# A change to a kernel

A Trainium2 kernel in raw Bass. Each change is traced through the code before it is run; then its result is given, and at the end why.

## The inputs

The reference program's inputs, by name, type and shape:

~~~text
L0_attn_hidden_states: float32 [4, 256, 512]
L0_attn_Wqkv: float32 [512, 544]
L0_attn_Wo: float32 [512, 512]
L0_ffn_qweight_gu: uint32 [64, 2752]
L0_ffn_qzeros_gu: uint32 [4, 344]
L0_ffn_scales_gu: float32 [4, 2752]
L0_ffn_g_idx_gu: int32 [512]
L0_ffn_qweight_down: uint32 [172, 512]
L0_ffn_qzeros_down: uint32 [10, 64]
L0_ffn_scales_down: float32 [10, 512]
L0_ffn_g_idx_down: int32 [1376]
~~~

## The kernel

This version passes the check below. Parts that the changes do not touch are left out, as marked.

~~~python
from contextlib import ExitStack
import numpy as np
import concourse.bass as bass
from concourse import mybir
F32 = mybir.dt.float32
F32R = mybir.dt.float32r
BF16 = mybir.dt.bfloat16
I32 = mybir.dt.int32
U32 = mybir.dt.uint32
ALU = mybir.AluOpType
ACT = mybir.ActivationFunctionType
AX_X = mybir.AxisListType.X
P = 128
EPS = 1e-5
def alibi_slopes(n):
    cp2 = 2 ** int(np.floor(np.log2(n)))
    base = 2.0 ** (-2.0 ** (-(np.log2(cp2) - 3)))
    return [float(np.float32(v)) for v in base ** np.arange(1, n + 1, dtype=np.float64)]
class Steps:
    def __init__(self, eng, sem, base=0):
        self.eng, self.sem, self.base, self.n = eng, sem, base, 0
    def did(self, ins):
        ins.then_inc(self.sem, 1)
        self.n += 1
    def wait(self):
        self.eng.wait_ge(self.sem, self.base + self.n)
def macaron_block(nc, x_in, w_qkv, w_o, qw_gu, qz_gu, sc_gu, gi_gu, qw_d, qz_d, sc_d, gi_d, out):
    B, S, D = x_in.shape
    T = B * S
    HD = (w_qkv.shape[1] - D) // 2
    NH = D // HD
    F = qw_d.shape[0] * 8
    G_GU, G_D = sc_gu.shape[0], sc_d.shape[0]
    TT = T // P
    KT = D // P
    NJ = (F + P - 1) // P
    HALF = 4 * P
    NHALF = T // HALF
    JA = 3
    FA, FB = JA * P, F - JA * P
    NG = NH // 4
    SLOPES = alibi_slopes(NH)
    RC = 2 * F + D
    KC = D + F
    EARLY = 2 * P
    assert (D, HD, S, TT % 4, NHALF) == (512, 16, 2 * P, 0, 2)
    def jw(j):
        return min(P, F - j * P)
    x_tiles = x_in.rearrange("b (t p) d -> (b t) p d", p=P)
    out_tiles = out.rearrange("b (t p) d -> (b t) p d", p=P)
    spill = nc.dram_tensor("gate_up_tail", (P, 2 * KT * 2 * FB), F32, kind="Internal").ap()
    at = [(nc.sbuf_base + 31) // 32 * 32]
    def place(name, shape, dt, size):
        t = nc.alloc_sbuf_tensor_at(name, shape, dt, offset=at[0])
        n = int(np.prod(shape[1:])) * size
        at[0] += (n + 31) // 32 * 32
        return t
# ... lines 58 to 75 left out
    dq_at = at[0]
    table = place("table", [P, RC], BF16, 2)
    onehot = place("onehot", [P, KC], BF16, 2)
    raw = place("raw", [P, 4, 512], I32, 4)
# ... lines 80 to 88 left out
    sraw = place("sraw", [P, RC], F32, 4)
    zint = place("zint", [P, RC], I32, 4)
    zraw = place("zraw", [P, RC // 8], I32, 4)
    gint = place("gint", [P, KC], I32, 4)
    gflt = place("gflt", [P, KC], F32, 4)
    assert at[0] <= top
    at[0] = dq_at
# ... lines 96 to 110 left out
    inv16 = place("inv16", [P, 2, 8, HD], F32, 4)
    assert at[0] <= top, (at[0], top)
    assert top <= nc.sbuf_usable_end, (top, nc.sbuf_usable_end)
    ctx = ExitStack()
    with ctx:
        bank = [ctx.enter_context(nc.psum_tensor(f"bank{n}", [P, 512], F32)) for n in range(8)]
        acc = bank[0:4]
        gate_ps, up_ps, z_ps, s_ps = bank[4], bank[5], bank[6], bank[7]
        def sem(name):
            return ctx.enter_context(nc.semaphore(name))
        x_in_s = [sem(f"x_loaded{n}") for n in range(5)]
        z_in = sem("zeros_loaded")
        gi_in = sem("groups_loaded")
        sa_in = sem("scales_early_loaded")
        sb_in = sem("scales_rest_loaded")
        raw_in = [sem(f"raw_loaded{n}") for n in range(4)]
        aw_in = sem("attn_weights_loaded")
        zeroed = sem("load_buffers_zeroed")
        zeroed_a = sem("early_scales_zeroed")
        consts = sem("consts_ready")
        rows_ok = sem("row_numbers_ready")
        pool_step = sem("pool_step")
        dve_step = sem("dve_step")
        z_unpacked = sem("zeros_unpacked")
        z_tab = sem("zeros_in_table")
        s_early = sem("early_scales_in_table")
        s_conv = sem("scale_part_converted")
        s_sub = sem("scale_rest_computed")
        oh_gu = sem("onehot_gate_up_ready")
        oh_d = sem("onehot_down_ready")
# ... lines 141 to 182 left out
        NC = 3 * NJ
        LAST = NG * B - 1
        early_gu = slice(0, EARLY)
        strips = vp[:, :, :, :].rearrange("p b k (h n) -> p b k h n", n=64 + HD)
        def tile_no(kind, s, t):
            return {"ffn": 4 * s + t + (8 if s >= 2 else 0), "attn": 8 + 2 * s + t}[kind]
        def chunk(c):
            if c < 2:
                return 0, c
            if c == NC - 1:
                return NJ - 1, 2
            j, kind = divmod(c - 2, 3)
            return (j, 2) if kind == 2 else (j + 1, kind)
        chunk_no = {chunk(c): c for c in range(NC)}
        def w_gu(part, kt, gu, j):
            if j < JA:
                return w_a[:, part, kt, gu, j * P:(j + 1) * P]
            return w_b[:, part, kt, gu, (j - JA) * P:(j - JA) * P + jw(j)]
        def dq_dst(part, c):
            j, kind = chunk(c)
            if kind == 2:
                return w_d[0:jw(j), part, j, :]
            if j < JA:
                return w_a[:, part, 2 * kind:2 * kind + 2, :, j * P:(j + 1) * P]
            return w_b[:, part, 2 * kind:2 * kind + 2, :, (j - JA) * P:(j - JA) * P + jw(j)]
        def chunk_of(buf, c):
            j, kind = chunk(c)
            if kind == 2:
                return buf[0:jw(j), 0:D]
            return buf[:, 0:4 * jw(j)].rearrange("p (k g n) -> p k g n", k=2, g=2)
        def gu_cols(t, cols):
            return t[:, 0:2 * F].rearrange("p (g n) -> p g n", g=2)[:, :, cols]
        @block.sync
        def _(sp):
            def load_raw(c):
                j, kind = chunk(c)
                if c >= 4:
                    sp.wait_ge(dq_mul, c - 3)
                if kind == 2:
                    src = bass.AP(qw_d.tensor, j * (P // 8) * D, [[D, jw(j) // 8], [0, 8], [1, D]])
                    sp.dma_start(raw[0:jw(j), c % 4, :], src).then_inc(raw_in[c % 4], 16)
                    return
                for k in range(2):
                    for g in range(2):
                        row0 = (2 * kind + k) * (P // 8)
                        src = bass.AP(qw_gu.tensor, row0 * 2 * F + g * F + j * P,
                                      [[2 * F, P // 8], [0, 8], [1, jw(j)]])
                        n = (2 * k + g) * jw(j)
                        sp.dma_start(raw[:, c % 4, n:n + jw(j)], src).then_inc(raw_in[c % 4], 16)
            for t in range(4):
                sp.dma_start(x[:, t, :], x_tiles[t]).then_inc(x_in_s[t], 16)
            sp.dma_start(gint[:, D:KC], bass.AP(gi_d.tensor, 0, [[0, P], [1, F]])).then_inc(gi_in, 16)
            for c in range(3):
                load_raw(c)
            for t in range(4, TT):
                sp.dma_start(x[:, t, :], x_tiles[t]).then_inc(x_in_s[4], 16)
            for c in range(3, NC):
                load_raw(c)
            sp.wait_ge(w_lo, NC)
            qkv_rows = w_qkv.rearrange("(k p) n -> p k n", p=P)
            sp.dma_start(wqkv[:, :, 0:D], qkv_rows[:, :, 0:D]).then_inc(aw_in, 16)
            sp.dma_start(wqkv[:, :, D + 8 * HD:D + 9 * HD], qkv_rows[:, :, D + HD:D + 2 * HD])\
                .then_inc(aw_in, 16)
            for k in range(KT):
                src = qkv_rows[:, k, D:D + HD].unsqueeze(1).to_broadcast([P, 8, HD])
                sp.dma_start(wqkv[:, k, D:D + 8 * HD].rearrange("p (c n) -> p c n", c=8), src)\
                    .then_inc(aw_in, 16)
            sp.dma_start(wo[:, :, :], w_o.rearrange("(k p) n -> p k n", p=P)).then_inc(aw_in, 16)
            tail = w_b[:, :, :, :, :].bitcast(F32).rearrange("p a k g n -> p (a k g n)")
            sp.dma_start(spill, tail).then_inc(spilled, 16)
            sp.wait_ge(spilled, 16)
            sp.wait_ge(a_pv, LAST + 1)
            sp.wait_ge(a_norm, LAST + 1)
            sp.dma_start(tail, spill).then_inc(refilled, 16)
            sp.wait_ge(refilled, 16)
            for t in range(TT):
                sp.wait_ge(x_upd, TT + t + 1)
                sp.dma_start(out_tiles[t], x[:, t, :]).then_inc(stored, 16)
            sp.wait_ge(stored, 16 * TT)
        @block.gpsimd
        def _(pool):
            st = Steps(pool, pool_step)
            st.did(nc.gpsimd.iota(pid[:, 0:1], [[0, 1]], base=0, channel_multiplier=1))
            nc.gpsimd.memset(zraw[:, :], 0).then_inc(zeroed, 1)
            nc.gpsimd.memset(gu_cols(sraw, slice(EARLY, F)), 0.0).then_inc(zeroed, 1)
            st.did(nc.gpsimd.memset(ident[:, :], 0.0))
            st.did(nc.gpsimd.iota(dist[:, 0, :], [[1, P]], base=0, channel_multiplier=-1,
                                  allow_small_or_imprecise_dtypes=True))
            st.did(nc.gpsimd.iota(dist[:, 1:3, :], [[P, 2], [1, P]], base=-P, channel_multiplier=-1,
                                  allow_small_or_imprecise_dtypes=True))
            st.wait()
            nc.gpsimd.affine_select(out=ident[:, :], in_=ident[:, :], compare_op=ALU.not_equal, fill=1.0,
                                    base=0, pattern=[[-1, P]], channel_multiplier=1).then_inc(consts, 1)
            for n in (0, 2):
                nc.gpsimd.affine_select(out=dist[:, n, :], in_=dist[:, n, :], compare_op=ALU.is_ge,
                                        fill=-1e33, base=0, pattern=[[-1, P]],
                                        channel_multiplier=1).then_inc(consts, 1)
            pool.wait_ge(gi_in, 32)
            pool.wait_ge(rows_ok, 1)
            gi, gf = gint[:, D:KC], gflt[:, D:KC]
            st.did(nc.gpsimd.tensor_scalar(gf.bitcast(I32), gi, 0.0, float(G_D), ALU.is_lt, ALU.mult))
            st.wait()
            st.did(nc.gpsimd.tensor_tensor(gi, gf.bitcast(I32), gi, ALU.add))
            st.wait()
            st.did(nc.gpsimd.tensor_scalar(gf, gi, float(G_D - 1), 0.0, ALU.min, ALU.max))
            st.wait()
            nc.gpsimd.tensor_scalar(onehot[:, D:KC], gf, row32[:, :], None, ALU.is_equal).then_inc(oh_d, 1)
            for c in range(NC):
                pool.wait_ge(w_hi, c + 1)
                nc.gpsimd.tensor_tensor(dq_dst(1, c), chunk_of(wf[:, c % 2, :], c),
                                        dq_dst(0, c).bitcast(F32), ALU.subtract).then_inc(w_lo, 1)
            pool.wait_ge(spilled, 16)
            pool.wait_ge(up_ok, 2 * NJ)
            nc.gpsimd.memset(vp[:, :, :, :], 0.0).then_inc(vp_set, 1)
        @block.scalar
        def _(act):
            act.dma_start(gint[:, 0:D], bass.AP(gi_gu.tensor, 0, [[0, P], [1, D]])).then_inc(gi_in, 16)
            act.wait_ge(zeroed, 1)
            act.dma_start(zraw[96:96 + G_GU, 0:F // 4], qz_gu).then_inc(z_in, 16)
            act.dma_start(zraw[96:96 + G_D, F // 4:RC // 8], qz_d).then_inc(z_in, 16)
            act.wait_ge(zeroed_a, 2)
            gu3 = sc_gu.rearrange("r (g n) -> r g n", g=2)
            for r in range(3):
                act.dma_start(gu_cols(sraw[32 * r:32 * r + G_GU, :], early_gu), gu3[:, :, early_gu])\
                    .then_inc(sa_in, 16)
                act.dma_start(sraw[32 * r:32 * r + G_D, 2 * F:RC], sc_d).then_inc(sa_in, 16)
            act.wait_ge(zeroed, 2)
            for r in range(3):
                act.dma_start(gu_cols(sraw[32 * r:32 * r + G_GU, :], slice(EARLY, F)),
                              gu3[:, :, EARLY:F]).then_inc(sb_in, 16)
            act.wait_ge(z_unpacked, 8)
            nc.scalar.copy(gu_cols(table[96:128, :], early_gu), gu_cols(zint[96:128, :], early_gu))\
                .then_inc(z_tab, 1)
            nc.scalar.copy(table[96:128, 2 * F:RC], zint[96:128, 2 * F:RC]).then_inc(z_tab, 1)
            def xt_high(s, t):
                act.wait_ge(tr_ok, tile_no("ffn", s, t) + 1)
                src = bank[6 + t % 2][:, :].rearrange("p (k n) -> p k n", k=KT)
                nc.scalar.copy(xt[:, 0, :, t * P:(t + 1) * P], src).then_inc(xt_hi, 1)
            def dq_high(c):
                act.wait_ge(dq_mul, c + 1)
                nc.scalar.copy(dq_dst(0, c), chunk_of(wf[:, c % 2, :], c)).then_inc(w_hi, 1)
            def silu(s, j):
                n = NJ * s + j
                act.wait_ge(gate_ok, n + 1)
                if n >= 2:
                    act.wait_ge(h_ok, n - 1)
                nc.scalar.activation(sil[0:jw(j), n % 2, :], gate_ps[0:jw(j), :], ACT.Silu)\
                    .then_inc(sil_ok, 1)
            def h_high(s, j):
                n = NJ * s + j
                act.wait_ge(h_ok, n + 1)
                if n >= 2:
                    act.wait_ge(down_ok, n - 1)
                nc.scalar.copy(hs[0:jw(j), n % 2, 0, :], hf[0:jw(j), n % 2, :]).then_inc(h_hi, 1)
            def x_copy(b):
                for t in range(2):
                    act.wait_ge(tr_ok, tile_no("attn", b, t) + 1)
                    nc.scalar.copy(xa[:, :, t * P:(t + 1) * P],
                                   bank[6 + t][:, :].rearrange("p (k n) -> p k n", k=KT)).then_inc(a_xt, 1)
            def k_high(b):
                act.wait_ge(a_kv, b + 1)
                for h in range(4):
                    nc.scalar.activation(kp[:, b % 2, 0, h, :], bank[6][:, 0:S], ACT.Copy,
                                         scale=headmask[:, h:h + 1]).then_inc(a_khi, 1)
            def q_high(b, i):
                act.wait_ge(a_q, 2 * b + i + 1)
                for g in range(4 * i, 4 * i + 4):
                    src = bank[7 - i][64 * (g % 2):64 * (g % 2) + 64, (g // 2 % 2) * S:(g // 2 % 2 + 1) * S]
                    nc.scalar.activation(qp[0:64, b % 2, g, :], src, ACT.Copy, scale=HD ** -0.5)\
                        .then_inc(a_qhi, 1)
            def scale_rest(r):
                rows = 96 - 32 * r
                if r == 0:
                    act.wait_ge(sb_in, 48)
                else:
                    act.wait_ge(s_sub, r)
                nc.scalar.copy(gu_cols(table[0:rows, :], slice(EARLY, F)),
                               gu_cols(sraw[0:rows, :], slice(EARLY, F))).then_inc(s_conv, 1)
            for t in range(4):
                xt_high(0, t)
            nc.scalar.copy(gu_cols(table[96:128, :], slice(EARLY, F)),
                           gu_cols(zint[96:128, :], slice(EARLY, F))).then_inc(z_tab, 1)
            scale_rest(0)
            dq_high(0)
            dq_high(1)
            for j in range(NJ):
                dq_high(3 * j + 2)
                silu(0, j)
                if j + 1 < NJ:
                    dq_high(3 * j + 3)
                if j == 0:
                    scale_rest(1)
                h_high(0, j)
                if j + 1 < NJ:
                    dq_high(3 * j + 4)
                if j == 0:
                    scale_rest(2)
            for t in range(4):
                xt_high(1, t)
            for j in range(NJ):
                silu(1, j)
                h_high(1, j)
                if j == 6:
                    act.wait_ge(w_lo, NC)
                    x_copy(0)
            act.wait_ge(spilled, 16)
            k_high(0)
            q_high(0, 0)
            q_high(0, 1)
            def exps(n):
                act.wait_ge(a_max, n + 1)
                g, u = divmod(n, 3)
                if u == 0 and g >= 2:
                    act.wait_ge(a_inv, g - 1)
                heads, w, first = (4, P, 0) if u == 0 else (2, S, 2 + 2 * u)
                for h in range(heads):
                    r = sc[:, n % 4, h * w:(h + 1) * w]
                    ins = nc.scalar.activation(r, r, ACT.Exp, bias=nmax[:, n % 4, h:h + 1],
                                               accum_out=sums[:, g % 2, first + h:first + h + 1])
                ins.then_inc(a_exp, 1)
            def exp_t(n):
                g, u = divmod(n, 3)
                act.wait_ge(a_pt, n + 1)
                heads = pt[:, g % 2, :].rearrange("p (h n) -> p h n", h=4)
                if u == 0:
                    dst, src = heads[:, :, 0:P], bank[2 + n % 2][:, :].rearrange("p (h n) -> p h n", h=4)
                else:
                    dst = heads[:, 2 * u - 2:2 * u, P:3 * P]
                    src = bank[2 + n % 2][:, :].rearrange("p (h n) -> p h n", h=2)
                nc.scalar.copy(dst, src).then_inc(a_ptc, 1)
            def between(m):
                b, g = divmod(m, NG)
                if b + 1 < B:
                    if g == 1:
                        x_copy(b + 1)
                    if g == 3:
                        k_high(b + 1)
                    if g in (4, 5):
                        q_high(b + 1, g - 4)
                elif g in (4, 5):
                    xt_high(2, 2 * g - 8)
                    xt_high(2, 2 * g - 7)
            def rden_copy(g):
                act.wait_ge(a_pv, g + 1)
                if g >= 2:
                    act.wait_ge(a_norm, g - 1)
                nc.scalar.copy(rden[0:64, g % 2, :], bank[4 + g % 2][0:64, S:2 * S]).then_inc(a_rden, 1)
            for n in range(3):
                exps(n)
# ... lines 432 to 451 left out
        def _(dve):
            st = Steps(dve, dve_step)
            def moments(tiles):
                for t in tiles:
                    st.did(nc.vector.bn_stats(stats[:, t % 4, :], x[:, t, :]))
                st.wait()
                for t in tiles:
                    st.did(nc.vector.bn_aggr(mv[:, t, :], stats[:, t % 4, :]))
            def rstd_seed(half):
                a, u, y = nwt[:, 0, :], nwt[:, 1, :], rstd[:, 4 * half:4 * half + 4]
                st.wait()
                st.did(nc.vector.tensor_scalar(a, mv[:, 4 * half:4 * half + 4, 1], EPS, None, ALU.add))
                st.wait()
                st.did(nc.vector.tensor_scalar(u.bitcast(I32), a.bitcast(I32), 1, None,
                                               ALU.logical_shift_right))
                st.wait()
                st.did(nc.vector.tensor_scalar(y.bitcast(I32), u.bitcast(I32), -1.0, float(0x5f3759df),
                                               ALU.mult, ALU.add))
                st.did(nc.vector.tensor_scalar(a, a, -0.5, None, ALU.mult))
            def rstd_step(half):
                a, u, y = nwt[:, 0, :], nwt[:, 1, :], rstd[:, 4 * half:4 * half + 4]
                st.wait()
                st.did(nc.vector.tensor_tensor(u, y, y, ALU.mult))
                st.wait()
                st.did(nc.vector.tensor_tensor(u, u, a, ALU.mult))
                st.wait()
                st.did(nc.vector.scalar_tensor_tensor(out=y, in0=u, scalar=1.5, in1=y, op0=ALU.add,
                                                      op1=ALU.mult))
            def rstds(half):
                rstd_seed(half)
                for _ in range(3):
                    rstd_step(half)
                st.wait()
            def xn_tile(n, tile):
                if n >= 2:
                    dve.wait_ge(tr_ok, n - 1)
                nc.vector.tensor_scalar(xn[:, n % 2, :], x[:, tile, :], mv[:, tile, 0:1],
                                        rstd[:, tile:tile + 1], ALU.subtract, ALU.mult).then_inc(xn_ok, 1)
            def xt_low(s, t):
                dve.wait_ge(xt_hi, 4 * s + t + 1)
                src = bank[6 + t % 2][:, :].rearrange("p (k n) -> p k n", k=KT)
                nc.vector.tensor_tensor(xt[:, 1, :, t * P:(t + 1) * P], src,
                                        xt[:, 0, :, t * P:(t + 1) * P].bitcast(F32), ALU.subtract)\
                    .then_inc(xt_lo, 1)
            def ffn_xn(s, t):
                xn_tile(tile_no("ffn", s, t), 4 * (s % 2) + t)
            def dequant(c):
                j, kind = chunk(c)
                dve.wait_ge(raw_in[c % 4], sum(16 if chunk(k)[1] == 2 else 64
                                               for k in range(c % 4, c + 1, 4)))
                rows = jw(j) if kind == 2 else P
                flat = raw[0:rows, c % 4, 0:(D if kind == 2 else 4 * jw(j))]
                st.did(nc.vector.tensor_scalar(flat, flat, shifts[0:rows, :], 15,
                                               ALU.logical_shift_right, ALU.bitwise_and))
                if c >= 2:
                    dve.wait_ge(w_lo, c - 1)
                dve.wait_ge(dq_bc, c + 1)
                st.wait()
                w = chunk_of(wf[:, c % 2, :], c)
                st.did(nc.vector.scalar_tensor_tensor(out=w, in0=chunk_of(raw[:, c % 4, :], c), scalar=1.0,
                                                      in1=chunk_of(z_ps, c), op0=ALU.subtract,
                                                      op1=ALU.subtract))
                st.wait()
                nc.vector.tensor_tensor(w, w, chunk_of(s_ps, c), ALU.mult).then_inc(dq_mul, 1)
            def h_mul(s, j):
                n = NJ * s + j
                dve.wait_ge(up_ok, n + 1)
                dve.wait_ge(sil_ok, n + 1)
                if n >= 2:
                    dve.wait_ge(h_hi, n - 1)
                nc.vector.tensor_tensor(hf[0:jw(j), n % 2, :], sil[0:jw(j), n % 2, :],
                                        up_ps[0:jw(j), :], ALU.mult).then_inc(h_ok, 1)
            def h_low(s, j):
                n = NJ * s + j
                dve.wait_ge(h_hi, n + 1)
                nc.vector.tensor_tensor(hs[0:jw(j), n % 2, 1, :], hf[0:jw(j), n % 2, :],
                                        hs[0:jw(j), n % 2, 0, :].bitcast(F32), ALU.subtract)\
                    .then_inc(h_lo, 1)
            def ffn_out(s):
                dve.wait_ge(down_ok, NJ * (s + 1))
                for t in range(4):
                    r = x[:, 4 * (s % 2) + t, :]
                    nc.vector.scalar_tensor_tensor(out=r, in0=acc[t][:, :], scalar=0.5, in1=r,
                                                   op0=ALU.mult, op1=ALU.add).then_inc(x_upd, 1)
            nc.vector.memset(gu_cols(sraw[0:96, :], early_gu), 0.0).then_inc(zeroed_a, 1)
            nc.vector.memset(sraw[0:96, 2 * F:RC], 0.0).then_inc(zeroed_a, 1)
            dve.wait_ge(pool_step, 1)
            st.did(nc.vector.tensor_scalar(shifts[:, :], pid[:, 0:1], 7, 2, ALU.bitwise_and,
                                           ALU.logical_shift_left))
            st.did(nc.vector.tensor_scalar(pid[:, 1:2], pid[:, 0:1], 31, None, ALU.bitwise_and))
            st.did(nc.vector.tensor_scalar(pid[:, 2:3], pid[:, 0:1], 63, 4, ALU.bitwise_and,
                                           ALU.logical_shift_right))
            st.wait()
            nc.vector.tensor_copy(row32[:, :], pid[:, 1:2]).then_inc(rows_ok, 1)
            st.did(nc.vector.tensor_copy(hsel[:, :], pid[:, 2:3]))
            st.wait()
            for h in range(4):
                st.did(nc.vector.tensor_scalar(headmask[:, h:h + 1], hsel[:, :], float(h), None,
                                               ALU.is_equal))
            for t in range(4):
                dve.wait_ge(x_in_s[t], 16)
                st.did(nc.vector.bn_stats(stats[:, t, :], x[:, t, :]))
            st.wait()
            for t in range(4):
                st.did(nc.vector.bn_aggr(mv[:, t, :], stats[:, t, :]))
            dve.wait_ge(z_in, 32)
            z = zint[96:128, :].rearrange("p (w e) -> p w e", e=8)
            for e in range(8):
                nc.vector.tensor_scalar(z[:, :, e], zraw[96:128, :], 4 * e, 15,
                                        ALU.logical_shift_right, ALU.bitwise_and).then_inc(z_unpacked, 1)
            rstds(0)
            ffn_xn(0, 0)
            ffn_xn(0, 1)
            dve.wait_ge(gi_in, 32)
            gi, gf = gint[:, 0:D], gflt[:, 0:D]
            dve.wait_ge(rows_ok, 1)
            st.did(nc.vector.tensor_scalar(gf, gi, 0.0, float(G_GU), ALU.is_lt, ALU.mult))
            st.wait()
            st.did(nc.vector.tensor_tensor(gf, gf, gi, ALU.add))
            st.wait()
            st.did(nc.vector.tensor_scalar(gf, gf, float(G_GU - 1), 0.0, ALU.min, ALU.max))
            st.wait()
            nc.vector.tensor_scalar(onehot[:, 0:D], gf, row32[:, :], None, ALU.is_equal).then_inc(oh_gu, 1)
            for t in range(2):
                xt_low(0, t)
                ffn_xn(0, t + 2)
            dve.wait_ge(sa_in, 96)
            for rows in (96, 64, 32):
                for cols in (lambda t: gu_cols(t, early_gu), lambda t: t[:, 2 * F:RC]):
                    ins = nc.vector.tensor_copy(cols(table[0:rows, :]), cols(sraw[0:rows, :]))
                    if rows == 32:
                        ins.then_inc(s_early, 1)
                    else:
                        st.did(ins)
                if rows > 32:
                    st.wait()
                    for cols in (lambda t: gu_cols(t, early_gu), lambda t: t[:, 2 * F:RC]):
                        st.did(nc.vector.tensor_tensor(cols(sraw[0:rows - 32, :]), cols(sraw[0:rows - 32, :]),
                                                       cols(table[0:rows - 32, :]), ALU.subtract))
                    st.wait()
            for t in range(2, 4):
                xt_low(0, t)
            dequant(0)
            dequant(1)
            def scale_remainder(r):
                dve.wait_ge(s_conv, r + 1)
                rows = 64 - 32 * r
                cols = gu_cols(sraw[0:rows, :], slice(EARLY, F))
                nc.vector.tensor_tensor(cols, cols, gu_cols(table[0:rows, :], slice(EARLY, F)),
                                        ALU.subtract).then_inc(s_sub, 1)
            for t in range(4):
                dve.wait_ge(x_in_s[4], 64)
            for j in range(NJ):
                dequant(3 * j + 2)
                if j + 1 < NJ:
                    dequant(3 * j + 3)
                if j == 0:
                    scale_remainder(0)
                h_mul(0, j)
                if j + 1 < NJ:
                    dequant(3 * j + 4)
                if j == 0:
                    scale_remainder(1)
                h_low(0, j)
                if j == NJ - 3:
                    moments(range(4, 6))
                if j == NJ - 2:
                    moments(range(6, 8))
                    rstds(1)
                    ffn_xn(1, 0)
                    ffn_xn(1, 1)
            for t in range(4):
                xt_low(1, t)
                if t < 2:
                    ffn_xn(1, t + 2)
            ffn_out(0)
            for j in range(NJ):
                h_mul(1, j)
                h_low(1, j)
                if j == 2:
                    dve.wait_ge(x_upd, 4)
                    moments(range(4))
                if j == 3:
                    rstds(0)
                    for t in range(2):
                        xn_tile(tile_no("attn", 0, t), t)
            def k_low(b):
                if b == 0:
                    dve.wait_ge(vp_set, 1)
                dve.wait_ge(a_khi, 4 * b + 4)
                for kt in range(2):
                    v4 = bank[6][:, S + kt * HD * 4:S + (kt + 1) * HD * 4].rearrange("p (h n) -> p h n", h=4)
                    nc.vector.tensor_copy(strips[:, b % 2, kt, :, 0:HD], v4).then_inc(a_vp, 1)
                for h in range(4):
                    nc.vector.scalar_tensor_tensor(out=kp[:, b % 2, 1, h, :], in0=bank[6][:, 0:S],
                                                   scalar=headmask[:, h:h + 1],
                                                   in1=kp[:, b % 2, 0, h, :].bitcast(F32),
                                                   op0=ALU.mult, op1=ALU.subtract).then_inc(a_klo, 1)
            def q_low(b, i):
                dve.wait_ge(a_qhi, NG * b + 4 * i + 4)
                for g in range(4 * i, 4 * i + 4):
                    src = bank[7 - i][64 * (g % 2):64 * (g % 2) + 64, (g // 2 % 2) * S:(g // 2 % 2 + 1) * S]
                    nc.vector.scalar_tensor_tensor(out=qp[64:128, b % 2, g, :], in0=src, scalar=HD ** -0.5,
                                                   in1=qp[0:64, b % 2, g, :].bitcast(F32),
                                                   op0=ALU.mult, op1=ALU.subtract).then_inc(a_qlo, 1)
            def attn_out(b, t):
                dve.wait_ge(a_y, 2 * b + t + 1)
                r = x[:, 2 * b + t, :]
                nc.vector.tensor_tensor(r, bank[7 - t][:, :], r, ALU.add).then_inc(a_x, 1)
# ... lines 661 to 664 left out
            def unit(n):
                return (4, P) if n % 3 == 0 else (2, S)
            def biased(n):
# ... lines 668 to 673 left out
                for h in range(heads):
                    slope = SLOPES[4 * (g % NG) + (h if u == 0 else 2 * u - 2 + h)]
                    ins = nc.vector.scalar_tensor_tensor(
                        out=sc[:, n % 4, h * w:(h + 1) * w], in0=d, scalar=slope,
                        in1=bank[n % 2][:, h * w:(h + 1) * w], op0=ALU.mult, op1=ALU.add)
                ins.then_inc(a_sb, 1)
            def maxima(n):
                heads, w = unit(n)
                dve.wait_ge(a_sb, n + 1)
                nc.vector.tensor_reduce(nmax[:, n % 4, 0:heads],
                                        sc[:, n % 4, :].rearrange("p (h n) -> p h n", h=heads),
                                        AX_X, ALU.max, negate=True).then_inc(a_max, 1)
            def inverses(g):
                dve.wait_ge(a_exp, 3 * g + 3)
                nc.vector.reciprocal(inv[:, g % 2, :], sums[:, g % 2, :]).then_inc(a_inv, 1)
            def inverse_copies(g):
                dve.wait_ge(a_inv, g + 1)
                if g >= 2:
                    dve.wait_ge(a_pv, g - 1)
                nc.vector.tensor_copy(inv16[:, g % 2, :, :],
                                      inv[:, g % 2, :].unsqueeze(2).to_broadcast([P, 8, HD]))\
                    .then_inc(a_inv16, 1)
            def normalise(g):
                o, b = bank[4 + g % 2], g // NG
                dve.wait_ge(a_rden, g + 1)
                r = 64 * (g % 2)
                nc.vector.tensor_tensor(at_t[r:r + 64, b % 2, g % NG // 2, :], o[0:64, 0:S],
                                        rden[0:64, g % 2, :], ALU.mult).then_inc(a_norm, 1)
            def between(m):
# ... lines 703 to 711 left out
                if b + 2 < B and g == 7:
                    st.wait()
                    for t in range(2):
                        xn_tile(tile_no("attn", b + 2, t), 2 * b + 4 + t)
# ... lines 716 to 727 left out
                else:
# ... lines 729 to 731 left out
                    if g in (2, 4):
                        st.wait()
                        ffn_xn(2, g - 2)
                        ffn_xn(2, g - 1)
# ... lines 736 to 787 left out
        def _(pe):
            def transposes(n, ps):
                pe.wait_ge(xn_ok, n + 1)
                for k in range(KT):
                    ins = nc.tensor.transpose(ps[:, k * P:(k + 1) * P], xn[:, n % 2, k * P:(k + 1) * P],
                                              ident[:, :])
                ins.then_inc(tr_ok, 1)
            def ffn_transposes(s, t):
                if t >= 2:
                    pe.wait_ge(xt_lo, 4 * s + t - 1)
                transposes(tile_no("ffn", s, t), bank[6 + t % 2])
            def broadcasts(c):
# ... lines 800 to 802 left out
                if c == chunk_no[EARLY // P, 0]:
                    pe.wait_ge(s_conv, 3)
                    pe.wait_ge(z_tab, 3)
                if c >= 1:
                    pe.wait_ge(dq_mul, c)
                for ps, lo, hi in ((z_ps, 96, 128), (s_ps, 0, 96)):
# ... lines 809 to 811 left out
                    else:
                        for k in range(2):
                            kt = 2 * kind + k
                            ins = nc.tensor.matmul(
                                ps[:, 2 * k * jw(j):2 * (k + 1) * jw(j)].rearrange("p (g n) -> p g n", g=2),
                                onehot[lo:hi, kt * P:(kt + 1) * P],
                                gu_cols(table[lo:hi, :], slice(j * P, j * P + jw(j))), start=True, stop=True)
                ins.then_inc(dq_bc, 1)
            PARTS = ((0, 0), (1, 0), (0, 1))
            def gate_up(s, j, gu):
# ... lines 822 to 829 left out
                if n >= 1:
                    pe.wait_ge(*((sil_ok, n) if gu == 0 else (h_ok, n)))
                ps = (gate_ps, up_ps)[gu]
                for k in range(KT):
# ... lines 834 to 836 left out
                    for q, (a, b) in enumerate(PARTS):
                        ins = nc.tensor.matmul(ps[0:jw(j), :], w_gu(a, k, gu, j), xt[:, b, k, :],
                                               start=(k == 0 and q == 0), stop=(k == KT - 1 and q == 2))
                ins.then_inc((gate_ok, up_ok)[gu], 1)
            def down(s, j):
                n = NJ * s + j
# ... lines 843 to 849 left out
                for t in range(4):
                    for q, (a, b) in enumerate(PARTS):
                        ins = nc.tensor.matmul(acc[t][:, :], hs[0:jw(j), n % 2, a, t * P:(t + 1) * P],
                                               w_d[0:jw(j), b, j, :],
                                               start=(j == 0 and q == 0), stop=(j == NJ - 1 and q == 2))
                ins.then_inc(down_ok, 1)
            def project_k(b):
                pe.wait_ge(a_xt, 2 * b + 2)
                if b == 0:
                    pe.wait_ge(aw_in, 16 * (KT + 3))
                for k in range(KT):
                    nc.tensor.matmul(bank[6][:, 0:S], wqkv[:, k, D:D + 8 * HD], xa[:, k, :], start=(k == 0),
                                     stop=(k == KT - 1))
            def project_v(kt):
                for k in range(KT):
                    v_cols = wqkv[:, k, D + 8 * HD:D + 9 * HD].unsqueeze(1).to_broadcast([P, 4, HD])
                    o = bank[6][:, S + kt * 4 * HD:S + (kt + 1) * 4 * HD].rearrange("p (h n) -> p h n", h=4)
                    ins = nc.tensor.matmul(o, xa[:, k, kt * P:(kt + 1) * P], v_cols,
                                           start=(k == 0), stop=(k == KT - 1))
                if kt == 1:
                    ins.then_inc(a_kv, 1)
            def project_q(b, i, steps):
                if i == 1 and steps[0] == 0:
                    pe.wait_ge(a_klo, 4 * b + 4)
                    pe.wait_ge(a_vp, 2 * b + 2)
                for n in steps:
                    m, k = divmod(n, KT)
                    ins = nc.tensor.matmul(bank[7 - i][:, m * S:(m + 1) * S],
                                           wqkv[:, k, (2 * i + m) * P:(2 * i + m + 1) * P], xa[:, k, :],
                                           start=(k == 0), stop=(k == KT - 1))
                if steps[-1] == 2 * KT - 1:
                    ins.then_inc(a_q, 1)
            def scores(n):
                g, u = divmod(n, 3)
# ... lines 884 to 892 left out
                for part in range(2):
# ... lines 894 to 897 left out
                    ins = nc.tensor.matmul(bank[n % 2][:, :].rearrange("p (h n) -> p h n", h=k.shape[1]),
                                           q, k, start=(part == 0), stop=(part == 1))
                ins.then_inc(a_s, 1)
            def exp_transposes(n):
                pe.wait_ge(a_exp, n + 1)
                if n >= 2:
                    pe.wait_ge(a_ptc, n - 1)
                for i in range(4):
                    ins = nc.tensor.transpose(bank[2 + n % 2][:, i * P:(i + 1) * P],
                                              sc[:, n % 4, i * P:(i + 1) * P], ident[:, :])
                ins.then_inc(a_pt, 1)
            def weighted_values(g, heads):
                b = g // NG
                if heads[0] == 0:
                    if g % NG == 0:
                        pe.wait_ge(a_vp, 2 * b + 2)
                    if g >= 2:
                        pe.wait_ge(a_norm, g - 1)
                pe.wait_ge(a_ptc, 3 * g + (3 if heads[-1] >= 2 else 2))
                o = bank[4 + g % 2]
                for h in heads:
# ... lines 919 to 924 left out
                if heads[-1] == 3:
                    pe.wait_ge(a_inv16, g + 1)
                    for t in range(2):
                        src = inv16[:, g % 2, 4 * t:4 * t + 4, :].rearrange("p h n -> p (h n)")
                        ins = nc.tensor.transpose(o[0:64, S + t * P:S + (t + 1) * P], src, ident[:, :])
                    ins.then_inc(a_pv, 1)
            def project_out(b, t, steps):
                pe.wait_ge(a_norm, NG * (b + 1))
                for k in steps:
                    ins = nc.tensor.matmul(bank[7 - t][:, :], at_t[:, b % 2, k, t * P:(t + 1) * P],
                                           wo[:, k, :], start=(k == 0), stop=(k == KT - 1))
                if steps[-1] == KT - 1:
                    ins.then_inc(a_y, 1)
            def extra(m, u):
                b, g = divmod(m, NG)
# ... lines 940 to 975 left out
            for j in range(NJ):
# ... lines 977 to 983 left out
                else:
                    pe.wait_ge(dq_mul, NC)
                    ffn_transposes(1, 0)
                    ffn_transposes(1, 1)
# ... lines 988 to 1041 left out
_INS = ["L0_attn_hidden_states", "L0_attn_Wqkv", "L0_attn_Wo", "L0_ffn_qweight_gu", "L0_ffn_qzeros_gu",
        "L0_ffn_scales_gu", "L0_ffn_g_idx_gu", "L0_ffn_qweight_down", "L0_ffn_qzeros_down",
        "L0_ffn_scales_down", "L0_ffn_g_idx_down"]
def kernel(**inputs):
# ... lines 1046 to 1049 left out
    for name in _INS:
# ... lines 1051 to 1054 left out
        args.append(nc.dram_tensor(f"in_{name}", a.shape, mybir.dt.from_np(a.dtype), kind="ExternalInput").ap())
    shape = inputs["L0_attn_hidden_states"].shape
    out = nc.dram_tensor("out", shape, F32, kind="ExternalOutput").ap()
# ... lines 1058 to 1061 left out
~~~

## The check

Each version is built for the chip and then run in the instruction-level simulator with its race detector on. The run must end, and the outputs must be finite and agree with the reference within bounds. A version can fail by a data race, a semaphore race, a deadlock, NaN or inf, wrong values, a read of memory that it has not written, or a refusal by the build. The simulator fills memory that was never written with NaN and refuses most reads of bytes that still belong to an earlier tile.

## Change 1, to the kernel above

~~~diff
--- before.py
+++ after.py
@@ -42,7 +42,7 @@
     SLOPES = alibi_slopes(NH)
     RC = 2 * F + D
     KC = D + F
-    EARLY = 2 * P
+    EARLY = 3 * P
     assert (D, HD, S, TT % 4, NHALF) == (512, 16, 2 * P, 0, 2)
     def jw(j):
         return min(P, F - j * P)
@@ -120,7 +120,8 @@
             return ctx.enter_context(nc.semaphore(name))
         x_in_s = [sem(f"x_loaded{n}") for n in range(5)]
         z_in = sem("zeros_loaded")
-        gi_in = sem("groups_loaded")
+        gi_in = sem("gate_up_groups_loaded")
+        gi_d_in = sem("down_groups_loaded")
         sa_in = sem("scales_early_loaded")
         sb_in = sem("scales_rest_loaded")
         raw_in = [sem(f"raw_loaded{n}") for n in range(4)]
@@ -231,12 +232,14 @@
                         sp.dma_start(raw[:, c % 4, n:n + jw(j)], src).then_inc(raw_in[c % 4], 16)
             for t in range(4):
                 sp.dma_start(x[:, t, :], x_tiles[t]).then_inc(x_in_s[t], 16)
-            sp.dma_start(gint[:, D:KC], bass.AP(gi_d.tensor, 0, [[0, P], [1, F]])).then_inc(gi_in, 16)
-            for c in range(3):
+            for c in range(2):
+                load_raw(c)
+            sp.dma_start(gint[:, D:KC], bass.AP(gi_d.tensor, 0, [[0, P], [1, F]])).then_inc(gi_d_in, 16)
+            for c in range(2, 4):
                 load_raw(c)
             for t in range(4, TT):
                 sp.dma_start(x[:, t, :], x_tiles[t]).then_inc(x_in_s[4], 16)
-            for c in range(3, NC):
+            for c in range(4, NC):
                 load_raw(c)
             sp.wait_ge(w_lo, NC)
             qkv_rows = w_qkv.rearrange("(k p) n -> p k n", p=P)
@@ -264,7 +267,7 @@
             st = Steps(pool, pool_step)
             st.did(nc.gpsimd.iota(pid[:, 0:1], [[0, 1]], base=0, channel_multiplier=1))
             nc.gpsimd.memset(zraw[:, :], 0).then_inc(zeroed, 1)
-            nc.gpsimd.memset(gu_cols(sraw, slice(EARLY, F)), 0.0).then_inc(zeroed, 1)
+            nc.gpsimd.memset(gu_cols(sraw[0:32, :], slice(EARLY, F)), 0.0).then_inc(zeroed, 1)
             st.did(nc.gpsimd.memset(ident[:, :], 0.0))
             st.did(nc.gpsimd.iota(dist[:, 0, :], [[1, P]], base=0, channel_multiplier=-1,
                                   allow_small_or_imprecise_dtypes=True))
@@ -277,7 +280,7 @@
                 nc.gpsimd.affine_select(out=dist[:, n, :], in_=dist[:, n, :], compare_op=ALU.is_ge,
                                         fill=-1e33, base=0, pattern=[[-1, P]],
                                         channel_multiplier=1).then_inc(consts, 1)
-            pool.wait_ge(gi_in, 32)
+            pool.wait_ge(gi_d_in, 16)
             pool.wait_ge(rows_ok, 1)
             gi, gf = gint[:, D:KC], gflt[:, D:KC]
             st.did(nc.gpsimd.tensor_scalar(gf.bitcast(I32), gi, 0.0, float(G_D), ALU.is_lt, ALU.mult))
@@ -296,20 +299,16 @@
             nc.gpsimd.memset(vp[:, :, :, :], 0.0).then_inc(vp_set, 1)
         @block.scalar
         def _(act):
-            act.dma_start(gint[:, 0:D], bass.AP(gi_gu.tensor, 0, [[0, P], [1, D]])).then_inc(gi_in, 16)
             act.wait_ge(zeroed, 1)
             act.dma_start(zraw[96:96 + G_GU, 0:F // 4], qz_gu).then_inc(z_in, 16)
             act.dma_start(zraw[96:96 + G_D, F // 4:RC // 8], qz_d).then_inc(z_in, 16)
+            act.dma_start(gint[:, 0:D], bass.AP(gi_gu.tensor, 0, [[0, P], [1, D]])).then_inc(gi_in, 16)
             act.wait_ge(zeroed_a, 2)
             gu3 = sc_gu.rearrange("r (g n) -> r g n", g=2)
-            for r in range(3):
-                act.dma_start(gu_cols(sraw[32 * r:32 * r + G_GU, :], early_gu), gu3[:, :, early_gu])\
-                    .then_inc(sa_in, 16)
-                act.dma_start(sraw[32 * r:32 * r + G_D, 2 * F:RC], sc_d).then_inc(sa_in, 16)
+            act.dma_start(gu_cols(sraw[0:G_GU, :], early_gu), gu3[:, :, early_gu]).then_inc(sa_in, 16)
+            act.dma_start(sraw[0:G_D, 2 * F:RC], sc_d).then_inc(sa_in, 16)
             act.wait_ge(zeroed, 2)
-            for r in range(3):
-                act.dma_start(gu_cols(sraw[32 * r:32 * r + G_GU, :], slice(EARLY, F)),
-                              gu3[:, :, EARLY:F]).then_inc(sb_in, 16)
+            act.dma_start(gu_cols(sraw[0:G_GU, :], slice(EARLY, F)), gu3[:, :, EARLY:F]).then_inc(sb_in, 16)
             act.wait_ge(z_unpacked, 8)
             nc.scalar.copy(gu_cols(table[96:128, :], early_gu), gu_cols(zint[96:128, :], early_gu))\
                 .then_inc(z_tab, 1)
@@ -351,13 +350,13 @@
                     nc.scalar.activation(qp[0:64, b % 2, g, :], src, ACT.Copy, scale=HD ** -0.5)\
                         .then_inc(a_qhi, 1)
             def scale_rest(r):
-                rows = 96 - 32 * r
+                rows = slice(64 - 32 * r, 96 - 32 * r)
                 if r == 0:
-                    act.wait_ge(sb_in, 48)
+                    act.wait_ge(sb_in, 16)
                 else:
                     act.wait_ge(s_sub, r)
-                nc.scalar.copy(gu_cols(table[0:rows, :], slice(EARLY, F)),
-                               gu_cols(sraw[0:rows, :], slice(EARLY, F))).then_inc(s_conv, 1)
+                nc.scalar.copy(gu_cols(table[rows, :], slice(EARLY, F)),
+                               gu_cols(sraw[0:32, :], slice(EARLY, F))).then_inc(s_conv, 1)
             for t in range(4):
                 xt_high(0, t)
             nc.scalar.copy(gu_cols(table[96:128, :], slice(EARLY, F)),
@@ -366,18 +365,22 @@
             dq_high(0)
             dq_high(1)
             for j in range(NJ):
-                dq_high(3 * j + 2)
+                if j + 1 < NJ:
+                    dq_high(3 * j + 2)
                 silu(0, j)
                 if j + 1 < NJ:
                     dq_high(3 * j + 3)
-                if j == 0:
-                    scale_rest(1)
-                h_high(0, j)
                 if j + 1 < NJ:
+                    h_high(0, j)
                     dq_high(3 * j + 4)
-                if j == 0:
-                    scale_rest(2)
-            for t in range(4):
+                if j < 2:
+                    scale_rest(j + 1)
+                if j == NJ - 1:
+                    dq_high(NC - 1)
+                    xt_high(1, 0)
+                    xt_high(1, 1)
+                    h_high(0, j)
+            for t in range(2, 4):
                 xt_high(1, t)
             for j in range(NJ):
                 silu(1, j)
@@ -533,8 +536,8 @@
                     r = x[:, 4 * (s % 2) + t, :]
                     nc.vector.scalar_tensor_tensor(out=r, in0=acc[t][:, :], scalar=0.5, in1=r,
                                                    op0=ALU.mult, op1=ALU.add).then_inc(x_upd, 1)
-            nc.vector.memset(gu_cols(sraw[0:96, :], early_gu), 0.0).then_inc(zeroed_a, 1)
-            nc.vector.memset(sraw[0:96, 2 * F:RC], 0.0).then_inc(zeroed_a, 1)
+            nc.vector.memset(gu_cols(sraw[0:32, :], early_gu), 0.0).then_inc(zeroed_a, 1)
+            nc.vector.memset(sraw[0:32, 2 * F:RC], 0.0).then_inc(zeroed_a, 1)
             dve.wait_ge(pool_step, 1)
             st.did(nc.vector.tensor_scalar(shifts[:, :], pid[:, 0:1], 7, 2, ALU.bitwise_and,
                                            ALU.logical_shift_left))
@@ -562,7 +565,7 @@
             rstds(0)
             ffn_xn(0, 0)
             ffn_xn(0, 1)
-            dve.wait_ge(gi_in, 32)
+            dve.wait_ge(gi_in, 16)
             gi, gf = gint[:, 0:D], gflt[:, 0:D]
             dve.wait_ge(rows_ok, 1)
             st.did(nc.vector.tensor_scalar(gf, gi, 0.0, float(G_GU), ALU.is_lt, ALU.mult))
@@ -575,19 +578,19 @@
             for t in range(2):
                 xt_low(0, t)
                 ffn_xn(0, t + 2)
-            dve.wait_ge(sa_in, 96)
-            for rows in (96, 64, 32):
+            dve.wait_ge(sa_in, 32)
+            for row0 in (64, 32, 0):
                 for cols in (lambda t: gu_cols(t, early_gu), lambda t: t[:, 2 * F:RC]):
-                    ins = nc.vector.tensor_copy(cols(table[0:rows, :]), cols(sraw[0:rows, :]))
-                    if rows == 32:
+                    ins = nc.vector.tensor_copy(cols(table[row0:row0 + 32, :]), cols(sraw[0:32, :]))
+                    if row0 == 0:
                         ins.then_inc(s_early, 1)
                     else:
                         st.did(ins)
-                if rows > 32:
+                if row0 > 0:
                     st.wait()
                     for cols in (lambda t: gu_cols(t, early_gu), lambda t: t[:, 2 * F:RC]):
-                        st.did(nc.vector.tensor_tensor(cols(sraw[0:rows - 32, :]), cols(sraw[0:rows - 32, :]),
-                                                       cols(table[0:rows - 32, :]), ALU.subtract))
+                        st.did(nc.vector.tensor_tensor(cols(sraw[0:32, :]), cols(sraw[0:32, :]),
+                                                       cols(table[row0:row0 + 32, :]), ALU.subtract))
                     st.wait()
             for t in range(2, 4):
                 xt_low(0, t)
@@ -595,35 +598,42 @@
             dequant(1)
             def scale_remainder(r):
                 dve.wait_ge(s_conv, r + 1)
-                rows = 64 - 32 * r
-                cols = gu_cols(sraw[0:rows, :], slice(EARLY, F))
-                nc.vector.tensor_tensor(cols, cols, gu_cols(table[0:rows, :], slice(EARLY, F)),
+                rows = slice(64 - 32 * r, 96 - 32 * r)
+                cols = gu_cols(sraw[0:32, :], slice(EARLY, F))
+                nc.vector.tensor_tensor(cols, cols, gu_cols(table[rows, :], slice(EARLY, F)),
                                         ALU.subtract).then_inc(s_sub, 1)
+                dve.wait_ge(s_sub, r + 1)
             for t in range(4):
                 dve.wait_ge(x_in_s[4], 64)
             for j in range(NJ):
                 dequant(3 * j + 2)
                 if j + 1 < NJ:
                     dequant(3 * j + 3)
-                if j == 0:
-                    scale_remainder(0)
+                else:
+                    for t in range(2):
+                        xt_low(1, t)
+                        ffn_xn(1, t + 2)
                 h_mul(0, j)
                 if j + 1 < NJ:
                     dequant(3 * j + 4)
-                if j == 0:
-                    scale_remainder(1)
                 h_low(0, j)
+                if j < 2:
+                    scale_remainder(j)
+                if j == NJ - 5:
+                    moments(range(4, 6))
+                if j == NJ - 4:
+                    moments(range(6, 8))
+                    rstd_seed(1)
                 if j == NJ - 3:
-                    moments(range(4, 6))
+                    rstd_step(1)
+                    rstd_step(1)
                 if j == NJ - 2:
-                    moments(range(6, 8))
-                    rstds(1)
+                    rstd_step(1)
+                    st.wait()
                     ffn_xn(1, 0)
                     ffn_xn(1, 1)
-            for t in range(4):
+            for t in range(2, 4):
                 xt_low(1, t)
-                if t < 2:
-                    ffn_xn(1, t + 2)
             ffn_out(0)
             for j in range(NJ):
                 h_mul(1, j)
~~~

### Trace

1. The hunks, in order.
- `EARLY` goes from 256 to 384: it moves the column split of `sraw`, `table`, `zint` and the chunk `chunk_no[EARLY // P, 0]`.
- A new semaphore `gi_d_in` is added beside `gi_in`.
- SP: the `gint[:, D:KC]` load increments `gi_d_in` and follows raw chunks 0 and 1; chunk 3 is loaded before x tiles 4 to 7.
- Pool: the late `sraw` memset covers partitions 0:32 only; the wait becomes `gi_d_in` >= 16.
- ACT: the `gint[:, 0:D]` load moves after the `zraw` loads; scales are loaded once into `sraw[0:G]` instead of three times.
- `scale_rest`: copies `sraw[0:32]` into `table[64-32r : 96-32r]`, waits `sb_in` >= 16.
- ACT j loop: `scale_rest(j + 1)` at j = 0, 1; the last trip is reordered with `xt_high(1, 0..1)`.
- DVE: early memsets cover 0:32; `gi_in` >= 16; `sa_in` >= 32.
- DVE early split: `row0` in (64, 32, 0), copy to `table[row0:row0 + 32]`, subtract from `sraw[0:32]`.
- `scale_remainder`: subtracts `table[rows]` from `sraw[0:32]`, then waits on `s_sub`.
- DVE j loop: `scale_remainder(j)` at j < 2; moments and rstd steps are spread over j = NJ-5 to NJ-2; `xt_low(1, 0..1)` moves into the last trip.

2. DMA counts. `gi_in` now has one DMA, giving 16, and DVE waits for 16. `gi_d_in` has one DMA and Pool waits for 16. `sa_in` has two DMAs, giving 32, and the wait is 32. `sb_in` has one, and the wait is 16. `z_in` stays at two DMAs and 32. Each wait takes the full count, so no partial value can meet it. `load_raw(3)` has no wait because `c >= 4` is false, and slot 3 is fresh. The per-slot sums in `dequant` do not depend on issue order across slots.

3. Is every read byte of `sraw` written first? DVE zeroes `sraw[0:32]` early and down columns (`zeroed_a` 2), Pool zeroes `sraw[0:32]` late columns (`zeroed` 2), and ACT waits on each before its DMA. All new reads are of `sraw[0:32, :]`. Partitions 32 to 127 are no longer read in the printed lines, so nothing unwritten is touched.

4. Values of the split. Early part: `row0` = 64 copies bf16(s) into `table[64:96]`, and `sraw[0:32]` becomes s - hi. `row0` = 32 copies bf16(s - hi) into `table[32:64]` and subtracts it. `row0` = 0 copies the rest into `table[0:32]`. The original left the same three parts in the same three quadrants, and the matmul over `(s_ps, 0, 96)` sums them. The late part follows the same sequence through `s_conv` and `s_sub`. The arithmetic is unchanged.

5. Legality of the new copies. `tensor_copy(table[64:96], sraw[0:32])` has one input and an output in another quadrant. The passing `q_high` reads `bank[..][64:128]` and writes `qp[0:64]` with a single tensor input, and the input-partition check quoted below names only instructions with several inputs. These copies, on DVE and in `scale_rest` on ACT, fall outside it.

6. Legality of the new subtractions. The line is `nc.vector.tensor_tensor(cols(sraw[0:32, :]), cols(sraw[0:32, :]), cols(table[row0:row0 + 32, :]), ALU.subtract)`. Both `sraw` and `table` come from `place`, that is `alloc_sbuf_tensor_at`, so both inputs are in SBUF.
- `row0` = 64: in0 starts at partition 0, in1 at 64, for both `cols` lambdas.
- `row0` = 32: in0 starts at 0, in1 at 32, again twice.
- `scale_remainder(0)`: `rows` = 64:96 against `sraw[0:32]`; `scale_remainder(1)`: 32:64 against 0:32.

The Trainium skill, "VectorE: DVE Perf Modes", states that the compiler back end compares the start partitions of the SBUF inputs of `tensor_tensor` and refuses the instruction with NCC_IBIR297 when they differ. Is the original exempt for a reason that carries over? There both inputs were `[0:rows - 32, :]` or `[0:rows, :]`, starting at 0. In `q_low` the input from another quadrant is PSUM, and `normalise` shifts only its output. The change makes six instructions with two SBUF inputs at different start partitions, and the build for the chip meets each of them.

7. The same page gives a run-time hang for such an instruction when a later DVE instruction follows with no wait. The early pair is followed by `st.wait()` and `scale_remainder` by `dve.wait_ge(s_sub, r + 1)`. Within a pair the second subtraction follows the first directly, with its second input in the same quadrant. These waits act at run time and do not alter the operands that the back end compares.

8. Can the later scale split deadlock? With `EARLY // P` = 3, `chunk(c)` gives (3, 0) for `divmod(c - 2, 3)` = (2, 0), so c = 8. `broadcasts(8)` waits for `s_conv` 3 and `z_tab` 3. ACT: `scale_rest(0)` comes before the loop. DVE `scale_remainder(0)` ends trip j = 0 after `dequant(4)` and needs `s_conv` 1. ACT `scale_rest(1)` ends trip 0 and needs `s_sub` 1. DVE `scale_remainder(1)` ends trip 1 after `dequant(7)` and needs `s_conv` 2. ACT `scale_rest(2)` ends trip 1 and needs `s_sub` 2. Chunks 0 to 7 have j <= 2, columns below 384, all early. `dequant(8)` comes in trip 2, after both remainders. The chain reaches `s_conv` 3 without needing chunk 8. The PE loop order is left out.

9. The last trip, j = NJ-1. DVE runs `dequant(NC - 1)`, then `xt_low(1, 0)` needing `xt_hi` 5. ACT runs `silu`, `dq_high(NC - 1)` needing `dq_mul` NC, then `xt_high(1, 0)` needing `tr_ok` 5. PE gives that after `pe.wait_ge(dq_mul, NC)`, with `xn_ok` 5 and 6 from trip NJ-2. `h_high(0, j)` needs `h_ok` NJ, which `h_mul` gives after the `xt_low` pair, provided `up_ok` NJ arrives. The position of `gate_up` and `down` against these transposes is in left-out lines, so this place stays open. `ffn_xn(1, 2)` is n = 6 and waits `tr_ok` 5 before reusing `xn` slot 0.

10. Statistics. `moments(range(4, 6))` uses `stats` slots 0 and 1, `range(6, 8)` slots 2 and 3, after `x_in_s[4]` 64. `rstd_seed` and `rstd_step` each open with `st.wait()`. Three steps run, two at NJ-3 and one at NJ-2, followed by `st.wait()` before `ffn_xn(1, 0)`. `nwt` has no other user between them, since `rstds(0)` runs before and after this loop.

11. Weighing. Counts, initial writes and values close in steps 2 to 4, and the `s_conv`/`s_sub` chain closes in step 8. Step 9 leaves a possible ordering fault in unseen PE lines, which could show only in a run. The mismatch of step 6 is fixed in the operands, independent of schedule, and arises when the kernel is built, before the simulator starts. The forecast is a refusal by the build at the `tensor_tensor` subtractions of `sraw[0:32]` and `table[64:96]` or `table[32:64]`.

Verdict before the run: the build refuses it (chance of passing: 10 in 100).

### Result

The version passed the check.

## Why change 1 passed

A near version failed with a data race:

~~~text
RaceCondition: Serialization hazard (Vector (DVE) instruction with SBUF inputs in different quadrants then Vector (DVE) read through the second SBUF read interface): the earlier instruction is DVE instruction #80 and engine DVE is only synchronized with DVE instructions through #77 when the current instruction issues; the earlier instruction's two SBUF tensor inputs start in different quadrants (groups of 32 partitions), the current one has two SBUF tensor inputs or may run in a two-port perf mode (trn2: and reads a quadrant of the earlier one's second input), and the engine does not wait until it is empty before any instruction after the earlier one, the current one included: it can hang.
[cut]
~~~

From that version to this one:

~~~diff
--- before.py
+++ after.py
@@ -603,4 +603,5 @@
                 nc.vector.tensor_tensor(cols, cols, gu_cols(table[rows, :], slice(EARLY, F)),
                                         ALU.subtract).then_inc(s_sub, 1)
+                dve.wait_ge(s_sub, r + 1)
             for t in range(4):
                 dve.wait_ge(x_in_s[4], 64)
~~~

The weak point is the six new subtractions of `table[64:96]` or `table[32:64]` from `sraw[0:32]`. Each has two SBUF inputs that start in different quadrants; before the change both inputs started at partition 0.

The rule comes from the Trainium skill, "VectorE: DVE Perf Modes", and the message repeats it. Such an instruction can hang with a later DVE instruction that reads a quadrant of its second input through the second read interface, unless a wait, a drain or a held instruction comes between.

In the early loop, the second subtraction of each pair has an input at quadrant 2 or 1, while the first input of the previous read started at 0. It is therefore held, and `st.wait()` follows it.

In `scale_remainder` the guard is `dve.wait_ge(s_sub, r + 1)`. Counting the DVE engine instructions from the first memset, #80 is the subtraction of `scale_remainder(0)`, and #77 is the `scalar_tensor_tensor` of `dequant(4)`, the last one that `st.wait()` covers before it. The next DVE instruction is the shift `tensor_scalar` of `dequant(5)` on `raw[0:128]`. Its operands all start at 0, so it is not held. It may run two-port, it covers quadrant 2, and only `raw_in` is waited on before it.

The same page says the compiler back end refuses such a `tensor_tensor` with NCC_IBIR297. The result disagrees: both versions were built, and the message treats the case as a hang hazard. Behaviour on a chip: not run.

The trace in hindsight. Step 6 went wrong with "the build for the chip meets each of them". It assumed without checking that this build applies the back end's NCC_IBIR297 comparison to these operands, and step 11 forecast that refusal, leaving 10 in 100 for a pass. Its count of six instructions is right.

No printed line shows why the build accepts them. Two signs pointed away from a certain refusal. The cited page also gives a run-time hang model for exactly this instruction form. And the added `dve.wait_ge(s_sub, r + 1)` makes DVE wait for its own increment, which fits that hazard.

Step 7 reached the real place, then set the waits aside and left open that "the second subtraction follows the first directly". The page's held rule closes it, since that instruction's `table` input starts outside quadrant 0. No step followed `scale_remainder` on to `dequant(5)` and `dequant(8)`. The counts in steps 2, 8 and 9 recount correctly.

To carry over. When a change gives a DVE `tensor_tensor` two SBUF inputs starting in different quadrants, follow each such instruction through the later DVE instructions, and check that a wait on it, a drain or a held instruction comes no later than the first one that reads a quadrant of its second input through the second read interface (that one itself may be the held one). Do not rank a build refusal as certain from the stated back-end check alone, since this build accepted the form.
